# Pre-norm masked cross-attention with query and output projections and residual

A Trainium2 kernel in raw Bass, and a series of changes to it. Each change is traced through the code, then its result is given.

The kernel normalises `x`, projects it with `wq` into 16 steps of one head group and one batch each, attends over `ctx` under a mask, and adds the `wout` projection to `x`. Operands of the projections and scores are split into high and low float32r parts, and the score rows carry a mask row and two rows with the negated maximum, so one matmul feeds the exponential. In each step the tensor block forms scores, values and sums over eight key tiles, the scalar block takes exponentials into the four-slot ring `PR`, Pool adds probability tiles into `acc`, and the vector block finds later steps' maxima and inverts the sums. The region `R` holds in turn the transposed `x`, the stacked keys and queries, and the output weights. Every order between engines and DMAs comes from explicit semaphore counts.

## The inputs

The reference program's inputs, by name, type and shape:

~~~text
x: float32 [2, 512, 1024]
ctx_4096: float32 [2, 1024, 1024]
mask_BxS2_bf1: bool [2, 1024]
L0_xattn_Wq: float32 [1024, 1024]
L0_xattn_Wout: float32 [1024, 1024]
L0_xattn_ln_gamma: float32 [1024]
L0_xattn_ln_beta: float32 [1024]
~~~

## The kernel

This version passes the check below.

~~~python
import numpy as np
import concourse.bass as bass
from concourse import mybir
F32 = mybir.dt.float32
F32R = mybir.dt.float32r
BF16 = mybir.dt.bfloat16
U8 = mybir.dt.uint8
ALU = mybir.AluOpType
ACT = mybir.ActivationFunctionType
BATCH, S, HID = 2, 512, 1024
T = 1024
HD = 32
P = 128
HPG = P // HD
GROUPS = HID // P
STEPS = GROUPS * BATCH
TOK = BATCH * S
TOK_TILES = TOK // P
KCH = HID // P
TT = T // P
ST = S // P
RING = 4
MASK = 3 * HD
BIAS = MASK + 1
ROWS = BIAS + 2
SCALE = float(HD) ** -0.5
EPS = 1e-5
BIG = 1.75 * 2.0 ** 127
POOL_TILES = (0, 1, 2, 4, 5, 6)
ADDS = len(POOL_TILES) - 1
SUM_SLOT = 1
FIRST_DIRECT = min(set(range(TT)) - set(POOL_TILES))
DVE_T = 32
STACKED = 2 * HPG * 16
M_ITEMS = HPG * ST
WOUT_BLOCKS = HID // P
SUMS_AT = (2, 5, 7)
LAST_SUMS_AT = (2, 3, 4)
PROJECTED = [0, 2, 1, 3] + list(range(4, STEPS))
def keys(a):
    return [("keys", a, 0)]
def maxima(a, *items):
    return [("max", a, i) for i in items]
def wout(o):
    return [("wout", 0, o)]
def bias(a):
    return [("bias", a, 0)]
FIRST_STEP = [
    ([], []),
    ([], maxima(1, 0, 1)),
    (maxima(1, 2), maxima(1, 3, 4)),
    (maxima(1, 5), keys(2) + maxima(1, 6)),
    (maxima(1, 7), maxima(1, 8, 9)),
    (maxima(1, 10), maxima(1, 11, 12)),
    (maxima(1, 13), maxima(1, 14, 15)),
    (maxima(2, 0), bias(1) + maxima(2, 1, 2, 3)),
]
STEP = [
    ([], keys(2)),
    (maxima(1, 4), maxima(1, 5, 6)),
    ([], maxima(1, 7, 8)),
    ([], maxima(1, 9, 10)),
    (maxima(1, 11), maxima(1, 12, 13)),
    ([], maxima(1, 14, 15)),
    ([], maxima(2, 0) + bias(1)),
    (maxima(2, 1), maxima(2, 2, 3)),
]
def is_first(n):
    return isinstance(n, int) and n == 0
def items_of(n):
    items = [([i for i in with_01 if n + i[1] < STEPS], [i for i in with_23 if n + i[1] < STEPS])
             for with_01, with_23 in (FIRST_STEP if n == 0 else STEP)]
    if n == STEPS - 2:
        items[TT - 1] = (wout(0), wout(1))
    if n == STEPS - 1:
        items = [([], []) for _ in range(TT)]
        for o, tt in zip(range(2, WOUT_BLOCKS), (1, 2, 3, 5, 6, 7)):
            items[tt] = ([], wout(o))
    return items
def flat(items):
    return [i for slot in items for part in slot for i in part]
def vector_items(items):
    return len(flat(items))
def with_group(g, first, count):
    return [("wq", g + 1)] + [("max", i) for i in range(first, first + count)]
WITH_GROUP = [with_group(0, 0, 0), with_group(1, 0, 2), with_group(2, 2, 4), with_group(3, 6, 3), with_group(4, 9, 3),
              with_group(5, 12, 3), with_group(6, 15, 1), [("bias", 0), ("keys", 1)]]
ORDER = [("wq", 0), ("keys", 0)] + [i for items in WITH_GROUP for i in items]
BUFFER = {item: at % 2 for at, item in enumerate(ORDER)}
FIRST_PARITY = len(ORDER) % 2
BEFORE = 3 + M_ITEMS
BEFORE_1 = BEFORE + vector_items(FIRST_STEP)
PER_STEP = vector_items(STEP)
STEP_PARITY = (FIRST_PARITY + len(flat(FIRST_STEP))) % 2
def vector_freed(n):
    return BEFORE_1 + PER_STEP * (n - 1)
VECTOR_FREED_LAST = vector_freed(STEPS - 2) + vector_items(items_of(STEPS - 2))
VECTOR_FREED_ALL = VECTOR_FREED_LAST + vector_items(items_of(STEPS - 1))
LAST_PARITY = (STEP_PARITY + len(flat(items_of(STEPS - 2)))) % 2
def build(nc, x, ctx, mask, wq, wout, gamma, beta, out):
    def sb(name, shape, dt):
        return nc.alloc_sbuf_tensor(name, shape, dt)
    ident = sb("ident", [P, P], F32)
    ones = sb("ones", [P, HD], F32)
    QA = sb("QA", [P, STEPS, S], F32)
    R = sb("R", [P, RING * HPG * (T + S)], F32R)
    KSZ, QSZ = HPG * T, HPG * S
    q_at = {2: RING * KSZ, 3: RING * KSZ + QSZ, 1: RING * KSZ + 2 * QSZ, 0: RING * KSZ + 3 * QSZ}
    KS = [R[:, r * KSZ:(r + 1) * KSZ].rearrange("p (h t) -> p h t", h=HPG) for r in range(RING)]
    QS = [R[:, q_at[r]:q_at[r] + QSZ].rearrange("p (h s) -> p h s", h=HPG) for r in range(RING)]
    XTh = [R[:, at:at + KCH * S].rearrange("p (k s) -> p k s", k=KCH) for at in (KSZ, 3 * KSZ)]
    XTl = [R[:, at:at + KCH * S].rearrange("p (k s) -> p k s", k=KCH) for at in (2 * KSZ, q_at[2])]
    KTh = sb("KTh", [P, T], F32R)
    KTl = sb("KTl", [P, T], F32R)
    WTh = [KTh[:, :], R[:, q_at[1]:q_at[1] + HID]]
    WTl = [KTl[:, :], R[:, q_at[1] + HID:q_at[1] + 2 * HID]]
    WOh = [R[:, at:at + GROUPS * S].rearrange("p (g n) -> p g n", n=S) for at in (0, 2 * KSZ)]
    WOl = [R[:, at:at + GROUPS * S].rearrange("p (g n) -> p g n", n=S) for at in (KSZ, q_at[1])]
    AH = [at.rearrange("p (g n) -> p g n", g=GROUPS) for at in (R[:, q_at[2]:q_at[2] + HID], KTh[:, :])]
    AL = [at.rearrange("p (g n) -> p g n", g=GROUPS) for at in (R[:, q_at[2] + HID:q_at[2] + 2 * HID], KTl[:, :])]
    C = [sb(f"C{r}", [P, TT, P], F32) for r in range(RING)]
    WR = [C[i][:, :, :].rearrange("p a c -> p (a c)") for i in range(2)]
    YT = [C[3][:, 4 * i:4 * i + 4, :].rearrange("p a c -> p (a c)") for i in range(2)]
    PR = sb("PR", [P, RING, HPG, S], F32)
    XS = PR[:, :, :, :].rearrange("p a b c -> p (a b c)").rearrange("p (t c) -> p t c", t=TOK_TILES)
    acc = sb("acc", [P, HPG, S], F32)
    WS = [acc[:, 2 * g:2 * g + 2, :].rearrange("p a b -> p (a b)") for g in range(2)]
    QT = sb("QT", [P, 2, S], F32R)
    QTh, QTl = QT[:, 0, :], QT[:, 1, :]
    rsum = sb("rsum", [P, S], F32)
    rcol = sb("rcol", [P, S // DVE_T], F32)
    warm = sb("warm", [P, 1], F32)
    BTh = sb("BTh", [HPG, S], F32R)
    BTl = sb("BTl", [HPG, S], F32R)
    mx = sb("mx", [P, 2, (ST - 1) * HPG + P], F32)
    onesrow = QA[0:2, STEPS - 8:STEPS - 4, :]
    maskadd = QA[0:BATCH, STEPS - 4:STEPS - 2, :].rearrange("p n s -> p (n s)")
    maskrow = rsum[0:BATCH, 0:T // 4].bitcast(U8)
    SPARE = 100
    aux = sb("aux", [P, P], F32)
    cols = sb("cols", [P, P], F32)
    stats = sb("stats", [P, TOK_TILES, 2, 6], F32)
    mv = sb("mv", [P, TOK_TILES, 2], F32)
    veps = sb("veps", [P, TOK_TILES], F32)
    sd = sb("sd", [P, TOK_TILES], F32)
    rstd = sb("rstd", [P, TOK_TILES], F32)
    newt = sb("newt", [P, TOK_TILES], F32)
    nmr = sb("nmr", [P, TOK_TILES], F32)
    GAM, BET = 0, 32
    MX = [nc.alloc_psum_tensor(f"MX{i}", [P, T], F32) for i in range(2)]
    SX = [nc.alloc_psum_tensor(f"SX{i}", [P, S], F32) for i in range(2)]
    PV = nc.alloc_psum_tensor("PV", [P, S], F32)
    SM = nc.alloc_psum_tensor("SM", [P, S], F32)
    QP = [PV, SM]
    sem = nc.alloc_semaphore
    const_done = sem("const_done")
    aux_in, aux_t, cols_ready = sem("aux_in"), sem("aux_t"), sem("cols_ready")
    mask_in, mask_ready = sem("mask_in"), sem("mask_ready")
    onesrow_ready, rows_in = sem("onesrow_ready"), [sem(f"rows_in{r}") for r in range(RING)]
    x_in = [sem(f"x_in{t}") for t in range(TOK_TILES)]
    chain = sem("chain")
    var_ready, sd_ready, norm_ready, xn_ready = sem("var_ready"), sem("sd_ready"), sem("norm_ready"), sem("xn_ready")
    xt_ready, y_ready, xt_split = sem("xt_ready"), sem("y_ready"), sem("xt_split")
    w_in = [sem(f"w_in{g}") for g in range(2)]
    wt_ready, wt_hi, wt_lo, q_done, q_copied = sem("wt_ready"), sem("wt_hi"), sem("wt_lo"), sem("q_done"), sem("q_copied")
    c_in = [sem(f"c_in{r}") for r in range(RING)]
    kt_ready, kt_hi, kt_lo, qt_hi, qt_lo = sem("kt_ready"), sem("kt_hi"), sem("kt_lo"), sem("qt_hi"), sem("qt_lo")
    keys_in, queries_in = sem("keys_in"), sem("queries_in")
    m_ready, mx_freed, bt_ready, bt_hi, bt_lo = (
        sem("m_ready"), sem("mx_freed"), sem("bt_ready"), sem("bt_hi"), sem("bt_lo"))
    bias_in = sem("bias_in")
    sums_turned, recip_ready = sem("sums_turned"), sem("recip_ready")
    scores_ready, exp_done, tile_used, pool_used = sem("scores_ready"), sem("exp_done"), sem("tile_used"), sem("pool_used")
    gate = sem("gate")
    pv_done, pv_copied, sums_done, rsum_done, attn_done = (
        sem("pv_done"), sem("pv_copied"), sem("sums_done"), sem("rsum_done"), sem("attn_done"))
    wo_in = [sem(f"wo_in{g}") for g in range(2)]
    wo_ready, wo_hi = sem("wo_ready"), sem("wo_hi")
    xr_in = [sem(f"xr_in{q}") for q in range(2)]
    ah_done, al_done, o_ready, o_added = sem("ah_done"), sem("al_done"), sem("o_ready"), sem("o_added")
    out_in = [sem(f"out_in{q}") for q in range(2)]
    ctx_v = ctx.rearrange("b (t p) (g c) -> p b t g c", p=P, c=P)
    xt_v = x.rearrange("b (t p) c -> p (b t) c", p=P)
    out_v = out.rearrange("b (t p) c -> p (b t) c", p=P)
    wq_v = wq.rearrange("(g p) c -> p g c", p=P)
    wo_v = wout.rearrange("(g p) c -> p g c", p=P)
    QAt = QA[:, :, :].rearrange("p (g b) s -> p g (b s)", b=BATCH)
    FIRST_ROWS, LATER_ROWS = 16 * 5, 16 * 3
    LOOPS = STEPS // RING - 1
    APART = range(LOOPS * RING + 1, STEPS)
    with nc.Block() as block:
        @block.sync
        def _(sp):
            def load_values(r, b, g):
                sp.dma_start(C[r][:, :, :], ctx_v[:, b, :, bass.ds(g, 1), :].rearrange("p t a c -> p t (a c)")).then_inc(c_in[r], 16)
            def load_wq(par, g):
                sp.dma_start(WS[par], wq_v[:, bass.ds(g, 1), :].rearrange("p a c -> p (a c)")).then_inc(w_in[par], 16)
            for t in range(ST):
                sp.dma_start(XS[:, t, :], xt_v[:, t, :]).then_inc(x_in[t], 16)
            load_values(0, 0, 0)
            load_wq(0, 0)
            for t in range(ST, TOK_TILES):
                sp.dma_start(XS[:, t, :], xt_v[:, t, :]).then_inc(x_in[t], 16)
            load_wq(1, 1)
            load_values(1, 1, 0)
            load_values(2, 0, 1)
            def key_rows(r):
                for h in range(HPG):
                    own = slice(h * HD, (h + 1) * HD)
                    sp.dma_start(KS[r][0:2 * HD, h, :].bitcast(F32),
                                 KTh[own, :].bitcast(F32).unsqueeze(1).to_broadcast([HD, 2, T])).then_inc(keys_in, 16)
                    sp.dma_start(KS[r][2 * HD:3 * HD, h, :].bitcast(F32), KTl[own, :].bitcast(F32)).then_inc(keys_in, 16)
            def query_rows(r):
                for h in range(HPG):
                    own = slice(h * HD, (h + 1) * HD)
                    sp.dma_start(QS[r][0:2 * HD, h, :].bitcast(F32), QT[own, :, :].bitcast(F32)).then_inc(queries_in, 16)
                    sp.dma_start(QS[r][2 * HD:3 * HD, h, :].bitcast(F32), QTh[own, :].bitcast(F32)).then_inc(queries_in, 16)
            def keys_split(n):
                sp.wait_ge(kt_hi, n + 1)
                sp.wait_ge(kt_lo, n + 1)
            def queries_split(n):
                sp.wait_ge(qt_hi, n + 1)
                sp.wait_ge(qt_lo, n + 1)
            def stack(n, u):
                queries_split(n)
                keys_split(n)
                key_rows(u % RING)
                query_rows(u % RING)
            def bias_rows(n, u):
                r = u % RING
                sp.wait_ge(bt_lo, n + 1)
                sp.dma_start(QS[r][BIAS:BIAS + 1, :, :].bitcast(F32), BTh[:, :].bitcast(F32)).then_inc(bias_in, 16)
                sp.dma_start(QS[r][BIAS + 1:ROWS, :, :].bitcast(F32), BTl[:, :].bitcast(F32)).then_inc(bias_in, 16)
            def fixed_rows():
                sp.wait_ge(onesrow_ready, 1)
                sp.wait_ge(mask_ready, 1)
                for b, row in enumerate((MASK, SPARE)):
                    sp.dma_start(KS[0][row:row + 1, :, :].bitcast(F32),
                                 maskadd[b:b + 1, :].unsqueeze(1).to_broadcast([1, HPG, T])).then_inc(rows_in[0], 16)
                sp.dma_start(QS[0][MASK:BIAS, :, :].bitcast(F32), onesrow[0:1, :, :]).then_inc(rows_in[0], 16)
                for half in range(2):
                    hs = slice(2 * half, 2 * half + 2)
                    sp.dma_start(KS[0][BIAS:ROWS, hs, :].rearrange("p h t -> p (h t)").bitcast(F32),
                                 onesrow.rearrange("p n s -> p (n s)")).then_inc(rows_in[0], 16)
            def later_rows(r):
                row = (MASK, SPARE)[r % BATCH]
                sp.dma_start(KS[r][MASK:BIAS, :, :].bitcast(F32), KS[0][row:row + 1, :, :].bitcast(F32)).then_inc(rows_in[r], 16)
                sp.dma_start(KS[r][BIAS:ROWS, :, :].bitcast(F32), KS[0][BIAS:ROWS, :, :].bitcast(F32)).then_inc(rows_in[r], 16)
                sp.dma_start(QS[r][MASK:BIAS, :, :].bitcast(F32), QS[0][MASK:BIAS, :, :].bitcast(F32)).then_inc(rows_in[r], 16)
            def next_wq(par, g):
                sp.wait_ge(wt_ready, g + 1)
                load_wq(par, g + 2)
            keys_split(0)
            key_rows(0)
            fixed_rows()
            next_wq(0, 0)
            next_wq(1, 1)
            queries_split(0)
            query_rows(0)
            with sp.Fori(1, GROUPS // 2 - 1) as i:
                for g in range(2):
                    next_wq(g, 2 * i + g)
            bias_rows(0, 0)
            sp.wait_ge(q_done, BATCH * GROUPS - 1)
            keys_split(1)
            key_rows(1)
            queries_split(1)
            sp.wait_ge(q_done, BATCH * GROUPS)
            query_rows(1)
            sp.wait_ge(rows_in[0], FIRST_ROWS)
            for r in range(1, RING):
                later_rows(r)
            load_values(3, 1, 1)
            stack(2, 2)
            bias_rows(1, 1)
            def step(n, u, g, values, stacks, bias):
                if values:
                    sp.wait_ge(pv_done, n)
                    load_values((u + 3) % RING, (u + 3) % BATCH, g)
                if stacks:
                    stack(n + 2, u + 2)
                if bias:
                    bias_rows(n + 1, u + 1)
            with sp.Fori(0, LOOPS) as j:
                for u in range(1, RING + 1):
                    step(RING * j + u, u, 2 * j + (u + 3) // BATCH, True, True, True)
            for n in APART:
                if n == STEPS - 2:
                    for g in range(2):
                        sp.wait_ge(pv_done, n - 1 + g)
                        sp.dma_start(WR[g], wo_v[:, g, :]).then_inc(wo_in[g], 16)
                step(n, n % RING, (n + 3) // BATCH, n + 3 < STEPS, n + 2 < STEPS, n + 1 < STEPS)
            with sp.Fori(0, WOUT_BLOCKS // 2 - 1) as i:
                for g in range(2):
                    sp.wait_ge(wo_ready, 2 * i + g + 1)
                    sp.dma_start(WR[g], wo_v[:, bass.ds(2 * i + g + 2, 1), :].rearrange("p a c -> p (a c)")).then_inc(wo_in[g], 16)
            sp.wait_ge(sums_done, STEPS)
            for q in range(2):
                sp.dma_start(XS[:, q, :], xt_v[:, q, :]).then_inc(xr_in[q], 16)
            def store(t, q):
                sp.wait_ge(o_added, 2 * t + 2)
                sp.dma_start(out_v[:, bass.ds(t, 1), :].rearrange("p a c -> p (a c)"), XS[:, 2 + q, :]).then_inc(out_in[q], 16)
            with sp.Fori(0, TOK_TILES // 2 - 1) as i:
                for q in range(2):
                    t = 2 * i + q
                    store(t, q)
                    sp.dma_start(XS[:, q, :], xt_v[:, bass.ds(t + 2, 1), :].rearrange("p a c -> p (a c)")).then_inc(xr_in[q], 16)
            store(TOK_TILES - 2, 0)
            for half in range(2):
                cs = slice(half * S, (half + 1) * S)
                sp.wait_ge(o_added, 2 * TOK_TILES - 1 + half)
                sp.dma_start(out_v[:, TOK_TILES - 1, cs], XS[:, 3, cs]).then_inc(out_in[1], 16)
            sp.wait_ge(out_in[0], 16 * TOK_TILES // 2)
            sp.wait_ge(out_in[1], 16 * (TOK_TILES // 2 + 1))
        @block.gpsimd
        def _(pool):
            pool.sem_inc(attn_done, 1)
            nc.gpsimd.memset(aux[:, :], 0.0).then_inc(const_done, 1)
            nc.gpsimd.memset(ident[:, :], 0.0).then_inc(const_done, 1)
            nc.gpsimd.memset(ones[:, :], 1.0).then_inc(const_done, 1)
            pool.wait_ge(const_done, 3)
            nc.gpsimd.affine_select(out=ident[:, :], in_=ident[:, :], compare_op=ALU.not_equal, fill=1.0,
                                    base=0, pattern=[[-1, P]], channel_multiplier=1).then_inc(const_done, 1)
            nc.gpsimd.memset(mx[:, :, :], 0.0).then_inc(const_done, 1)
            nc.gpsimd.memset(onesrow, 1.0).then_inc(onesrow_ready, 1)
            pool.sem_inc(pool_used, ADDS)
            def normalise(n):
                pool.wait_ge(pv_copied, n + 1)
                pool.wait_ge(rsum_done, n + 1)
                pool.sem_inc(gate, 1)
                at = QA[:, bass.ds(n, 1), :].rearrange("p a s -> p (a s)")
                nc.gpsimd.tensor_tensor(at, at, rsum[:, :], ALU.mult).then_inc(attn_done, 1)
            def add_probs(n, k):
                first, tt = POOL_TILES[0], POOL_TILES[k + 1]
                if k == 0:
                    if not is_first(n):
                        pool.wait_ge(sums_done, n)
                else:
                    pool.wait_ge(pool_used, ADDS * n + ADDS + k)
                pool.wait_ge(exp_done, 2 + TT * HPG * n + HPG * (tt + 1))
                a = PR[:, first % RING, :, :] if k == 0 else acc[:, :, :]
                nc.gpsimd.tensor_tensor(acc[:, :, :], a, PR[:, tt % RING, :, :], ALU.add).then_inc(pool_used, 1)
            def step(n, last=False):
                for k in range(ADDS):
                    add_probs(n, k)
                    if last and k == ADDS - 2:
                        normalise(n - 1)
                if not is_first(n) and not last:
                    normalise(n - 1)
            step(0)
            with pool.Fori(0, LOOPS) as j:
                for u in range(1, RING + 1):
                    step(RING * j + u)
            for n in APART:
                step(n, n == STEPS - 1)
            normalise(STEPS - 1)
        @block.scalar
        def _(act):
            act.wait_ge(const_done, 1)
            act.dma_start(aux[GAM:GAM + KCH, :], gamma.rearrange("(k p) -> k p", p=P)).then_inc(aux_in, 16)
            act.dma_start(aux[BET:BET + KCH, :], beta.rearrange("(k p) -> k p", p=P)).then_inc(aux_in, 16)
            act.dma_start(maskrow, mask).then_inc(mask_in, 16)
            def deviations(b):
                act.wait_ge(var_ready, b + 1)
                ts = slice(b * ST, (b + 1) * ST)
                nc.scalar.activation(sd[:, ts], veps[:, ts], ACT.Sqrt).then_inc(sd_ready, 1)
            def normalised(t):
                act.wait_ge(norm_ready, t // ST + 1)
                nc.scalar.activation(XS[:, t, :], XS[:, t, :], ACT.Identity, scale=rstd[:, t:t + 1],
                                     bias=nmr[:, t:t + 1]).then_inc(xn_ready, 1)
            def scaled(i):
                k = i % KCH
                act.wait_ge(xt_ready, i + 1)
                if i >= 2:
                    act.wait_ge(xt_split, i - 1)
                nc.scalar.activation(YT[i % 2], SX[i % 2][:, :], ACT.Identity, scale=cols[:, GAM + k:GAM + k + 1],
                                     bias=cols[:, BET + k:BET + k + 1]).then_inc(y_ready, 1)
            def key_high(n, par):
                act.wait_ge(kt_ready, n + 1)
                if not is_first(n):
                    act.wait_ge(keys_in, STACKED * n)
                nc.scalar.activation(KTh[:, :], MX[par][:, :], ACT.Copy).then_inc(kt_hi, 1)
            deviations(0)
            for t in range(ST):
                normalised(t)
            key_high(0, BUFFER["keys", 0])
            act.wait_ge(cols_ready, 1)
            scaled(0)
            deviations(1)
            for i in range(1, KCH):
                scaled(i)
                if i % 2:
                    normalised(ST + i // 2)
            def wt_high(g):
                act.wait_ge(wt_ready, g + 1)
                nc.scalar.activation(WTh[g % 2], MX[BUFFER["wq", g]][:, :], ACT.Copy).then_inc(wt_hi, 1)
            def q_copy(n, step_of):
                act.wait_ge(q_done, n + 1)
                nc.scalar.activation(QA[:, step_of, :], QP[step_of % BATCH][:, :], ACT.Copy).then_inc(q_copied, 1)
            def bias_high(n, par):
                act.wait_ge(bt_ready, n + 1)
                if not is_first(n):
                    act.wait_ge(bias_in, 32 * n)
                nc.scalar.activation(BTh[:, :], MX[par][0:HPG, 0:S], ACT.Copy).then_inc(bt_hi, 1)
            act.sem_inc(q_copied, 2)
            act.wait_ge(rows_in[0], FIRST_ROWS)
            act.wait_ge(keys_in, STACKED)
            wt_high(0)
            scaled(KCH)
            scaled(KCH + 1)
            wt_high(1)
            for i in range(KCH + 2, 2 * KCH):
                scaled(i)
            for n, step_of in enumerate(PROJECTED[:2 * BATCH]):
                if n == 2 * BATCH - 1:
                    act.wait_ge(q_done, 2 * BATCH - 1)
                    wt_high(2)
                q_copy(n, step_of)
            for g in range(2, GROUPS):
                if g + 1 < GROUPS:
                    act.wait_ge(q_done, BATCH * g)
                    wt_high(g + 1)
                else:
                    bias_high(0, BUFFER["bias", 0])
                    act.wait_ge(q_done, BATCH * g)
                    nc.scalar.activation(warm[:, :], cols[:, 0:1], ACT.Exp)
                    key_high(1, BUFFER["keys", 1])
                for b in range(BATCH):
                    q_copy(BATCH * g + b, BATCH * g + b)
            def exps(n, u, tt, pair):
                for h in (2 * pair, 2 * pair + 1):
                    q = TT * HPG * n + HPG * tt + h
                    if h == 0:
                        act.wait_ge(tile_used, TT * n + tt + 1)
                        old, m = (tt - RING, n) if tt >= RING else (tt + RING, n - 1)
                        if old in POOL_TILES:
                            act.wait_ge(pool_used, ADDS * m + ADDS + max(POOL_TILES.index(old), 1))
                    act.wait_ge(scores_ready, q + 1)
                    nc.scalar.activation(PR[:, tt % RING, h, :], SX[h % 2][:, :], ACT.Exp, scale=SCALE).then_inc(exp_done, 1)
            act.sem_inc(exp_done, 2)
            def pv_copy(n):
                act.wait_ge(pv_done, n + 1)
                nc.scalar.activation(QA[:, bass.ds(n, 1), :].rearrange("p a s -> p (a s)"), PV[:, :], ACT.Copy).then_inc(pv_copied, 1)
            def high_and_bias(n, items, at):
                for kind, a, i in items:
                    if kind == "keys":
                        key_high(n + a, at % 2)
                    if kind == "bias":
                        bias_high(n + a, at % 2)
                    at += 1
                return at
            def step(n, u, items, at, first=False):
                for tt in range(TT):
                    exps(n, u, tt, 0)
                    if tt == 0 and not first:
                        pv_copy(n - 1)
                    at = high_and_bias(n, items[tt][0], at)
                    exps(n, u, tt, 1)
                    at = high_and_bias(n, items[tt][1], at)
            step(0, 0, FIRST_STEP, FIRST_PARITY, first=True)
            with act.Fori(0, LOOPS) as j:
                for u in range(1, RING + 1):
                    step(RING * j + u, u, STEP, STEP_PARITY)
            for n in APART:
                step(n, n % RING, items_of(n), STEP_PARITY)
            pv_copy(STEPS - 1)
        @block.vector
        def _(dve):
            links = [0]
            def link(ins):
                links[0] += 1
                ins.then_inc(chain, 1)
                dve.wait_ge(chain, links[0])
            def statistics(b):
                ts = slice(b * ST, (b + 1) * ST)
                for t in range(b * ST, (b + 1) * ST):
                    dve.wait_ge(x_in[t], 16)
                    for half in range(2):
                        ins = nc.vector.bn_stats(stats[:, t, half, :], XS[:, t, half * S:(half + 1) * S])
                link(ins)
                for t in range(b * ST, (b + 1) * ST):
                    ins = nc.vector.bn_aggr(mv[:, t, :], stats[:, t, :, :].rearrange("p a b -> p (a b)"))
                link(ins)
                nc.vector.tensor_scalar(veps[:, ts], mv[:, ts, 1], EPS, None, ALU.add).then_inc(var_ready, 1)
            def norm_factors(b):
                ts = slice(b * ST, (b + 1) * ST)
                dve.wait_ge(sd_ready, b + 1)
                link(nc.vector.reciprocal(rstd[:, ts], sd[:, ts]))
                link(nc.vector.tensor_tensor(newt[:, ts], rstd[:, ts], rstd[:, ts], ALU.mult))
                link(nc.vector.tensor_tensor(newt[:, ts], newt[:, ts], veps[:, ts], ALU.mult))
                link(nc.vector.tensor_scalar(newt[:, ts], newt[:, ts], -0.5, 1.5, ALU.mult, ALU.add))
                link(nc.vector.tensor_tensor(rstd[:, ts], rstd[:, ts], newt[:, ts], ALU.mult))
                nc.vector.scalar_tensor_tensor(nmr[:, ts], mv[:, ts, 0], -1.0, rstd[:, ts], ALU.mult, ALU.mult).then_inc(norm_ready, 1)
            def split_x(i):
                b, k = divmod(i, KCH)
                dve.wait_ge(y_ready, i + 1)
                link(nc.vector.tensor_copy(XTh[b][:, k, :], YT[i % 2]))
                nc.vector.tensor_tensor(XTl[b][:, k, :], YT[i % 2], XTh[b][:, k, :].bitcast(F32), ALU.subtract).then_inc(xt_split, 1)
            def key_low(n, par):
                dve.wait_ge(kt_hi, n + 1)
                nc.vector.tensor_tensor(KTl[:, :], MX[par][:, :], KTh[:, :].bitcast(F32), ALU.subtract).then_inc(kt_lo, 1)
                dve.wait_ge(kt_lo, n + 1)
                dve.sem_inc(mx_freed, 1)
            def w_low(g):
                dve.wait_ge(wt_hi, g + 1)
                nc.vector.tensor_tensor(WTl[g % 2], MX[BUFFER["wq", g]][:, :], WTh[g % 2].bitcast(F32), ALU.subtract).then_inc(wt_lo, 1)
            statistics(0)
            norm_factors(0)
            dve.wait_ge(mask_in, 16)
            nc.vector.tensor_scalar(maskadd, maskrow, BIG, -BIG, ALU.mult, ALU.add).then_inc(mask_ready, 1)
            dve.wait_ge(aux_t, 1)
            nc.vector.tensor_copy(cols[:, :], SM[:, 0:P]).then_inc(cols_ready, 1)
            statistics(1)
            key_low(0, BUFFER["keys", 0])
            norm_factors(1)
            for i in range(KCH):
                split_x(i)
            w_low(0)
            split_x(KCH)
            split_x(KCH + 1)
            w_low(1)
            for i in range(KCH + 2, 2 * KCH):
                split_x(i)
            def split_queries(n):
                if not is_first(n):
                    dve.wait_ge(queries_in, STACKED * n)
                q = QA[:, bass.ds(n, 1), :].rearrange("p a s -> p (a s)")
                nc.vector.tensor_copy(QTh, q).then_inc(qt_hi, 1)
                dve.wait_ge(qt_hi, n + 1)
                nc.vector.tensor_tensor(QTl, q, QTh.bitcast(F32), ALU.subtract).then_inc(qt_lo, 1)
            def maximum(n, u, i, par):
                h, st = divmod(i, ST)
                c = st * HPG + h
                dve.wait_ge(m_ready, M_ITEMS * n + i + 1)
                nc.vector.tensor_reduce(mx[:, u % 2, c:c + 1], MX[par][:, :], mybir.AxisListType.X, ALU.max,
                                        negate=True).then_inc(mx_freed, 1)
            def bias_low(n, par):
                dve.wait_ge(bt_hi, n + 1)
                nc.vector.tensor_tensor(BTl[:, :], MX[par][0:HPG, 0:S], BTh[:, :].bitcast(F32), ALU.subtract).then_inc(bt_lo, 1)
                dve.wait_ge(bt_lo, n + 1)
                dve.sem_inc(mx_freed, 1)
            def invert_sums(n, part):
                if part == 0:
                    dve.wait_ge(sums_done, n + 1)
                    dve.wait_ge(attn_done, 1 + n)
                    nc.vector.transpose(rsum[:, :], SM[:, :]).then_inc(sums_turned, 1)
                if part == 1:
                    dve.wait_ge(sums_turned, n + 1)
                    nc.vector.reciprocal(rcol[:, :], rsum[:, :].rearrange("p (b i) -> p b i", i=DVE_T)[:, :, 0]).then_inc(recip_ready, 1)
                if part == 2:
                    dve.wait_ge(recip_ready, n + 1)
                    nc.vector.transpose(rsum[:, :].rearrange("p (b i) -> p b i", i=DVE_T),
                                        rcol[:, :].unsqueeze(2).to_broadcast([P, S // DVE_T, DVE_T])).then_inc(rsum_done, 1)
            dve.wait_ge(q_copied, 2 + 1)
            split_queries(0)
            for g in range(1, GROUPS):
                for item in WITH_GROUP[g]:
                    if item[0] == "wq":
                        w_low(item[1])
                    if item[0] == "max":
                        maximum(0, 0, item[1], BUFFER[item])
                if g == GROUPS - 4:
                    split_queries(1)
            bias_low(0, BUFFER["bias", 0])
            key_low(1, BUFFER["keys", 1])
            def wout_parts(o, par):
                half, n = divmod(o * P, S)
                src = MX[par][:, :].rearrange("p (g n) -> p g n", n=P)
                dve.wait_ge(wo_ready, o + 1)
                nc.vector.tensor_copy(WOh[half][:, :, n:n + P], src).then_inc(wo_hi, 1)
                dve.wait_ge(wo_hi, o + 1)
                nc.vector.tensor_tensor(WOl[half][:, :, n:n + P], src, WOh[half][:, :, n:n + P].bitcast(F32),
                                        ALU.subtract).then_inc(mx_freed, 1)
            def step(n, u, items, at, sums_at=SUMS_AT, first=False):
                for tt in range(TT):
                    if tt in sums_at and not first:
                        invert_sums(n - 1, sums_at.index(tt))
                    for kind, a, i in items[tt][0] + items[tt][1]:
                        if kind == "keys":
                            if a == 2:
                                split_queries(n + a)
                            key_low(n + a, at % 2)
                        if kind == "bias":
                            bias_low(n + a, at % 2)
                        if kind == "wout":
                            wout_parts(i, at % 2)
                        if kind == "max":
                            maximum(n + a, u + a, i, at % 2)
                        at += 1
            step(0, 0, FIRST_STEP, FIRST_PARITY, first=True)
            with dve.Fori(0, LOOPS) as j:
                for u in range(1, RING + 1):
                    n = RING * j + u
                    step(n, u, STEP, STEP_PARITY)
            for n in APART[:-1]:
                step(n, n % RING, items_of(n), STEP_PARITY)
            n = STEPS - 1
            step(n, n % RING, items_of(n), LAST_PARITY, LAST_SUMS_AT)
            def split_attn(t, q):
                src = QAt[:, :, bass.ds(t * P, P)]
                nc.vector.tensor_copy(AH[q][:, :, :], src).then_inc(ah_done, 1)
                dve.wait_ge(ah_done, t + 1)
                nc.vector.tensor_tensor(AL[q][:, :, :], src, AH[q][:, :, :].bitcast(F32), ALU.subtract).then_inc(al_done, 1)
            def add_residual(t, i, q, stored=True):
                dve.wait_ge(xr_in[q], 16 * (i + 1))
                if stored:
                    dve.wait_ge(out_in[q], 16 * i)
                for half in range(2):
                    dve.wait_ge(o_ready, 2 * t + half + 1)
                    cs = slice(half * S, (half + 1) * S)
                    nc.vector.tensor_tensor(XS[:, 2 + q, cs], XS[:, q, cs], MX[q][:, cs], ALU.add).then_inc(o_added, 1)
            dve.wait_ge(attn_done, STEPS)
            split_attn(0, 0)
            split_attn(1, 1)
            for part in range(3):
                invert_sums(STEPS - 1, part)
            for q in range(2):
                add_residual(q, 0, q, stored=False)
                split_attn(q + 2, q)
            dve.wait_ge(attn_done, 1 + STEPS)
            with dve.Fori(1, TOK_TILES // 2 - 1) as i:
                for q in range(2):
                    add_residual(2 * i + q, i, q)
                    split_attn(2 * i + q + 2, q)
            for q in range(2):
                add_residual(TOK_TILES - 2 + q, TOK_TILES // 2 - 1, q)
        @block.tensor
        def _(pe):
            pe.wait_ge(const_done, 5)
            def wt_transposes(g):
                pe.wait_ge(w_in[g % 2], 16 * (g // 2 + 1))
                for k in range(KCH):
                    ins = nc.tensor.transpose(MX[BUFFER["wq", g]][:, k * P:(k + 1) * P], WS[g % 2][:, k * P:(k + 1) * P], ident[:, :])
                ins.then_inc(wt_ready, 1)
            def keys_item(n, u, par, loads):
                pe.wait_ge(c_in[u % RING], 16 * loads)
                for t in range(TT):
                    ins = nc.tensor.transpose(MX[par][:, t * P:(t + 1) * P], C[u % RING][:, t, :], ident[:, :])
                ins.then_inc(kt_ready, 1)
            pe.wait_ge(aux_in, 32)
            nc.tensor.transpose(SM[:, 0:P], aux[:, :], ident[:, :]).then_inc(aux_t, 1)
            keys_item(0, 0, BUFFER["keys", 0], 1)
            def transpose_x(i):
                b, k = divmod(i, KCH)
                pe.wait_ge(xn_ready, (b + 1) * ST)
                if i >= 2:
                    pe.wait_ge(y_ready, i - 1)
                for t in range(ST):
                    ins = nc.tensor.transpose(SX[i % 2][:, t * P:(t + 1) * P], XS[:, b * ST + t, k * P:(k + 1) * P], ident[:, :])
                ins.then_inc(xt_ready, 1)
            def project(g, b, chunks=range(KCH)):
                ops = [(WTh, XTh), (WTl, XTh), (WTh, XTl)]
                for k in chunks:
                    for o, (w, v) in enumerate(ops):
                        ins = nc.tensor.matmul(QP[b][:, :], w[g % 2][:, k * P:(k + 1) * P], v[b][:, k, :],
                                               start=(k == 0 and o == 0), stop=(k == KCH - 1 and o == 2))
                if KCH - 1 in chunks:
                    ins.then_inc(q_done, 1)
            wt_transposes(0)
            for i in range(KCH + 2):
                transpose_x(i)
            pe.wait_ge(wt_lo, 1)
            wt_transposes(1)
            pe.wait_ge(xt_split, KCH)
            for k in range(KCH):
                if k >= 2:
                    transpose_x(KCH + k)
                project(0, 0, [k])
            pe.wait_ge(wt_lo, 2)
            pe.wait_ge(q_copied, 2 + 1)
            project(1, 0)
            pe.wait_ge(xt_split, BATCH * KCH)
            project(0, 1)
            def max_item(n, u, i, par):
                h, st = divmod(i, ST)
                if i == 0:
                    pe.wait_ge(keys_in, STACKED * (n + 1))
                    pe.wait_ge(queries_in, STACKED * (n + 1))
                for half in range(2):
                    cs = slice(half * S, (half + 1) * S)
                    ins = nc.tensor.matmul(MX[par][:, cs], QS[u % RING][0:BIAS, h, st * P:(st + 1) * P],
                                           KS[u % RING][0:BIAS, h, cs], start=True, stop=True)
                ins.then_inc(m_ready, 1)
            def bias_item(n, u, par):
                for st in range(ST):
                    ins = nc.tensor.transpose(MX[par][:, st * P:(st + 1) * P], mx[:, u % 2, st * HPG:st * HPG + P], ident[:, :])
                ins.then_inc(bt_ready, 1)
            def wout_item(o, par):
                pe.wait_ge(wo_in[o % 2], 16 * (o // 2 + 1))
                for k in range(KCH):
                    ins = nc.tensor.transpose(MX[par][:, k * P:(k + 1) * P], WR[o % 2][:, k * P:(k + 1) * P], ident[:, :])
                ins.then_inc(wo_ready, 1)
            def scores(n, u, tt, h):
                q = TT * HPG * n + HPG * tt + h
                if tt == 0 and h == 0:
                    pe.wait_ge(bias_in, 32 * (n + 1))
                pe.wait_ge(exp_done, q + 1)
                nc.tensor.matmul(SX[h % 2][:, :], KS[u % RING][0:ROWS, h, tt * P:(tt + 1) * P], QS[u % RING][0:ROWS, h, :],
                                 start=True, stop=True).then_inc(scores_ready, 1)
            def sum_probs(tile, start, stop):
                for h in range(HPG):
                    ins = nc.tensor.matmul(SM[h * HD:(h + 1) * HD, :], ones[:, :], tile(h), start=start, stop=stop,
                                           skip_group_check=True)
                return ins
            def values(n, u, tt):
                pe.wait_ge(exp_done, 2 + TT * HPG * n + HPG * (tt + 1))
                if tt == 0 and not is_first(n):
                    pe.wait_ge(pv_copied, n)
                for h in range(HPG):
                    ins = nc.tensor.matmul(PV[h * HD:(h + 1) * HD, :], C[u % RING][:, tt, h * HD:(h + 1) * HD],
                                           PR[:, tt % RING, h, :], start=(tt == 0), stop=(tt == TT - 1), skip_group_check=True)
                if tt == TT - 1:
                    ins.then_inc(pv_done, 1)
                if tt in POOL_TILES:
                    ins.then_inc(tile_used, 1)
            def direct_sum(n, tt):
                if tt not in POOL_TILES:
                    if tt == FIRST_DIRECT:
                        if not is_first(n):
                            pe.wait_ge(sums_turned, n)
                        ins = sum_probs(lambda h: PR[:, tt % RING, h, :], True, False)
                    else:
                        ins = sum_probs(lambda h: PR[:, tt % RING, h, :], False, False)
                    ins.then_inc(tile_used, 1)
            def last_sum(n):
                pe.wait_ge(pool_used, ADDS * n + 2 * ADDS)
                sum_probs(lambda h: acc[:, h, :], False, True).then_inc(sums_done, 1)
            def before_step_0(at):
                kind, i = ORDER[at]
                old, o = ORDER[at - 2]
                if old == "wq":
                    pe.wait_ge(wt_lo, o + 1)
                elif old == "keys":
                    pe.wait_ge(mx_freed, 1)
                elif old == "max":
                    pe.wait_ge(mx_freed, 1 + o + 1)
                if kind == "wq":
                    wt_transposes(i)
                elif kind == "max":
                    max_item(0, 0, i, at % 2)
                elif kind == "keys":
                    keys_item(i, i, at % 2, 1)
                else:
                    pe.wait_ge(mx_freed, 1 + M_ITEMS)
                    bias_item(0, 0, at % 2)
            at = 2 + len(WITH_GROUP[0])
            pe.wait_ge(rows_in[0], FIRST_ROWS)
            for g in range(1, GROUPS):
                end = at + len(WITH_GROUP[g])
                pe.wait_ge(wt_lo, g + 1)
                before_step_0(at)
                if g == GROUPS - 1:
                    at += 1
                    before_step_0(at)
                if g > 1:
                    pe.wait_ge(q_copied, 2 * g + 1)
                    project(g, 0)
                middle = (at + 1 + end + 1) // 2
                for i in range(at + 1, middle):
                    before_step_0(i)
                pe.wait_ge(q_copied, 2 * g + 2 if g > 1 else 2 * g + 3)
                project(g, 1)
                for i in range(middle, end):
                    before_step_0(i)
                at = end
            pe.sem_inc(tile_used, RING)
            def step(n, u, items, at, loads, freed, first=False):
                last_kind = None
                for tt in range(TT):
                    def mx_item(kind, a, i):
                        nonlocal at, freed, last_kind
                        pe.wait_ge(mx_freed, freed - (kind != "bias" or last_kind != ("max", M_ITEMS - 1)))
                        if kind == "keys":
                            keys_item(n + a, u + a, at % 2, loads)
                        elif kind == "bias":
                            bias_item(n + a, u + a, at % 2)
                        elif kind == "wout":
                            wout_item(i, at % 2)
                        else:
                            if first and i == 0:
                                pe.wait_ge(rows_in[a], LATER_ROWS)
                            max_item(n + a, u + a, i, at % 2)
                        at += 1
                        freed = freed + 1
                        last_kind = (kind, i)
                    scores(n, u, tt, 0)
                    scores(n, u, tt, 1)
                    with_01, with_23 = items[tt]
                    if tt >= 1:
                        values(n, u, tt - 1)
                    elif not first:
                        values(n - 1, u + RING - 1, TT - 1)
                    for item in with_01:
                        mx_item(*item)
                    scores(n, u, tt, 2)
                    scores(n, u, tt, 3)
                    for item in with_23[:1]:
                        mx_item(*item)
                    if tt >= 1:
                        direct_sum(n, tt - 1)
                    elif not first:
                        direct_sum(n - 1, TT - 1)
                    if tt == SUM_SLOT and not first:
                        last_sum(n - 1)
                    for item in with_23[1:]:
                        mx_item(*item)
            step(0, 0, FIRST_STEP, FIRST_PARITY, 1, BEFORE, first=True)
            pe.wait_ge(rows_in[RING - 1], LATER_ROWS)
            with pe.Fori(0, LOOPS) as j:
                for u in range(1, RING + 1):
                    n = RING * j + u
                    step(n, u, STEP, STEP_PARITY, j + 1 + (u + 2) // RING, vector_freed(n))
            for n in APART[:-1]:
                step(n, n % RING, items_of(n), STEP_PARITY, (n + 2) // RING + 1, vector_freed(n))
            n = STEPS - 1
            step(n, n % RING, items_of(n), LAST_PARITY, None, VECTOR_FREED_LAST)
            values(n, n % RING, TT - 1)
            direct_sum(n, TT - 1)
            def project_out(q, half):
                cs = slice(half * S, (half + 1) * S)
                ops = [(AH, WOh), (AL, WOh), (AH, WOl)]
                for g in range(GROUPS):
                    for o, (a, w) in enumerate(ops):
                        ins = nc.tensor.matmul(MX[q][:, cs], a[q][:, g, :], w[half][:, g, :],
                                               start=(g == 0 and o == 0), stop=(g == GROUPS - 1 and o == 2))
                ins.then_inc(o_ready, 1)
            pe.wait_ge(mx_freed, VECTOR_FREED_ALL - 1)
            pe.wait_ge(al_done, 1)
            project_out(0, 0)
            last_sum(STEPS - 1)
            pe.wait_ge(mx_freed, VECTOR_FREED_ALL)
            project_out(0, 1)
            pe.wait_ge(al_done, 2)
            project_out(1, 0)
            project_out(1, 1)
            with pe.Fori(1, TOK_TILES // 2) as i:
                for q in range(2):
                    pe.wait_ge(al_done, 2 * i + q + 1)
                    project_out(q, 0)
                    project_out(q, 1)
_INS = ["x", "ctx_4096", "mask_BxS2_bf1", "L0_xattn_Wq", "L0_xattn_Wout", "L0_xattn_ln_gamma", "L0_xattn_ln_beta"]
def kernel(**inputs):
    import numpy as _np
    import concourse.bacc as _bacc
    from concourse import mybir as _mybir
    from concourse.bass_utils import run_bass_kernel_spmd as _run
    nc = _bacc.Bacc("TRN2", target_bir_lowering=False, num_devices=1)
    arrays, args = {}, []
    for name in _INS:
        a = _np.ascontiguousarray(inputs[name])
        if a.dtype == _np.bool_:
            a = a.view(_np.uint8)
        arrays[f"in_{name}"] = a
        args.append(nc.dram_tensor(f"in_{name}", a.shape, _mybir.dt.from_np(a.dtype), kind="ExternalInput").ap())
    out = nc.dram_tensor("out_0", (BATCH, S, HID), F32, kind="ExternalOutput").ap()
    build(nc, *args, out)
    r = _run(nc, [arrays], core_ids=[0])
    return r.results[0]["out_0"]
~~~

## The check

Each version is built for the chip and then run in the instruction-level simulator with its race detector on. The run must end, and the outputs must be finite and agree with the reference within bounds. A version can fail by a data race (a PSUM bank conflict among them), a semaphore race, a deadlock, NaN or inf, wrong values, a read of memory that it has not written, or a refusal by the build. The simulator fills memory that was never written with NaN and refuses most reads of bytes that still belong to an earlier tile.

## Change 1, to the kernel above

~~~diff
--- before.py
+++ after.py
@@ -24,6 +24,7 @@
 BIAS = MASK + 1
 ROWS = BIAS + 2
 SCALE = float(HD) ** -0.5
+W_IN = [1, 0] + [g % 2 for g in range(2, GROUPS)]
 EPS = 1e-5
 BIG = 1.75 * 2.0 ** 127
 POOL_TILES = (0, 1, 2, 4, 5, 6)
@@ -36,7 +37,7 @@
 WOUT_BLOCKS = HID // P
 SUMS_AT = (2, 5, 7)
 LAST_SUMS_AT = (2, 3, 4)
-PROJECTED = [0, 2, 1, 3] + list(range(4, STEPS))
+PROJECTED = [0, 2, 3, 1] + list(range(4, STEPS))
 def keys(a):
     return [("keys", a, 0)]
 def maxima(a, *items):
@@ -222,9 +223,9 @@
                 sp.wait_ge(qt_hi, n + 1)
                 sp.wait_ge(qt_lo, n + 1)
             def stack(n, u):
-                queries_split(n)
                 keys_split(n)
                 key_rows(u % RING)
+                queries_split(n)
                 query_rows(u % RING)
             def bias_rows(n, u):
                 r = u % RING
@@ -383,17 +384,18 @@
             deviations(0)
             for t in range(ST):
                 normalised(t)
+            def wt_high(g):
+                act.wait_ge(wt_ready, g + 1)
+                nc.scalar.activation(WTh[W_IN[g]], MX[BUFFER["wq", g]][:, :], ACT.Copy).then_inc(wt_hi, 1)
             key_high(0, BUFFER["keys", 0])
             act.wait_ge(cols_ready, 1)
             scaled(0)
+            wt_high(0)
             deviations(1)
             for i in range(1, KCH):
                 scaled(i)
                 if i % 2:
                     normalised(ST + i // 2)
-            def wt_high(g):
-                act.wait_ge(wt_ready, g + 1)
-                nc.scalar.activation(WTh[g % 2], MX[BUFFER["wq", g]][:, :], ACT.Copy).then_inc(wt_hi, 1)
             def q_copy(n, step_of):
                 act.wait_ge(q_done, n + 1)
                 nc.scalar.activation(QA[:, step_of, :], QP[step_of % BATCH][:, :], ACT.Copy).then_inc(q_copied, 1)
@@ -403,19 +405,19 @@
                     act.wait_ge(bias_in, 32 * n)
                 nc.scalar.activation(BTh[:, :], MX[par][0:HPG, 0:S], ACT.Copy).then_inc(bt_hi, 1)
             act.sem_inc(q_copied, 2)
-            act.wait_ge(rows_in[0], FIRST_ROWS)
             act.wait_ge(keys_in, STACKED)
-            wt_high(0)
+            wt_high(1)
             scaled(KCH)
             scaled(KCH + 1)
-            wt_high(1)
+            q_copy(0, PROJECTED[0])
             for i in range(KCH + 2, 2 * KCH):
                 scaled(i)
-            for n, step_of in enumerate(PROJECTED[:2 * BATCH]):
+            for n in range(1, 2 * BATCH):
                 if n == 2 * BATCH - 1:
                     act.wait_ge(q_done, 2 * BATCH - 1)
                     wt_high(2)
-                q_copy(n, step_of)
+                q_copy(n, PROJECTED[n])
+            act.wait_ge(rows_in[0], FIRST_ROWS)
             for g in range(2, GROUPS):
                 if g + 1 < GROUPS:
                     act.wait_ge(q_done, BATCH * g)
@@ -503,7 +505,7 @@
                 dve.sem_inc(mx_freed, 1)
             def w_low(g):
                 dve.wait_ge(wt_hi, g + 1)
-                nc.vector.tensor_tensor(WTl[g % 2], MX[BUFFER["wq", g]][:, :], WTh[g % 2].bitcast(F32), ALU.subtract).then_inc(wt_lo, 1)
+                nc.vector.tensor_tensor(WTl[W_IN[g]], MX[BUFFER["wq", g]][:, :], WTh[W_IN[g]].bitcast(F32), ALU.subtract).then_inc(wt_lo, 1)
             statistics(0)
             norm_factors(0)
             dve.wait_ge(mask_in, 16)
@@ -513,13 +515,12 @@
             statistics(1)
             key_low(0, BUFFER["keys", 0])
             norm_factors(1)
-            for i in range(KCH):
+            split_x(0)
+            w_low(0)
+            for i in range(1, KCH):
                 split_x(i)
-            w_low(0)
-            split_x(KCH)
-            split_x(KCH + 1)
             w_low(1)
-            for i in range(KCH + 2, 2 * KCH):
+            for i in range(KCH, 2 * KCH):
                 split_x(i)
             def split_queries(n):
                 if not is_first(n):
@@ -652,25 +653,32 @@
                 ops = [(WTh, XTh), (WTl, XTh), (WTh, XTl)]
                 for k in chunks:
                     for o, (w, v) in enumerate(ops):
-                        ins = nc.tensor.matmul(QP[b][:, :], w[g % 2][:, k * P:(k + 1) * P], v[b][:, k, :],
+                        ins = nc.tensor.matmul(QP[b][:, :], w[W_IN[g]][:, k * P:(k + 1) * P], v[b][:, k, :],
                                                start=(k == 0 and o == 0), stop=(k == KCH - 1 and o == 2))
                 if KCH - 1 in chunks:
                     ins.then_inc(q_done, 1)
             wt_transposes(0)
-            for i in range(KCH + 2):
-                transpose_x(i)
+            transpose_x(0)
+            transpose_x(1)
             pe.wait_ge(wt_lo, 1)
-            wt_transposes(1)
-            pe.wait_ge(xt_split, KCH)
             for k in range(KCH):
-                if k >= 2:
-                    transpose_x(KCH + k)
+                if k == KCH // 2:
+                    wt_transposes(1)
+                if k + 2 < KCH:
+                    transpose_x(k + 2)
+                pe.wait_ge(xt_split, k + 1)
                 project(0, 0, [k])
+                if k + 2 >= KCH:
+                    transpose_x(k + 2)
             pe.wait_ge(wt_lo, 2)
             pe.wait_ge(q_copied, 2 + 1)
-            project(1, 0)
-            pe.wait_ge(xt_split, BATCH * KCH)
-            project(0, 1)
+            for k in range(KCH):
+                if k + 2 < KCH:
+                    transpose_x(KCH + k + 2)
+                project(1, 0, [k])
+            for k in range(KCH):
+                pe.wait_ge(xt_split, KCH + k + 1)
+                project(1, 1, [k])
             def max_item(n, u, i, par):
                 h, st = divmod(i, ST)
                 if i == 0:
@@ -759,7 +767,7 @@
                 for i in range(at + 1, middle):
                     before_step_0(i)
                 pe.wait_ge(q_copied, 2 * g + 2 if g > 1 else 2 * g + 3)
-                project(g, 1)
+                project(g if g > 1 else 0, 1)
                 for i in range(middle, end):
                     before_step_0(i)
                 at = end
~~~

The prologue places the `wq` groups through `W_IN`, splits group 0 earlier, interleaves `transpose_x` with `project` chunk by chunk, reorders `PROJECTED`, moves the scalar block's `rows_in[0]` wait, and stacks keys before queries. Two things are to be checked: whether `wt_high(2)` overwrites `WTh[0]` only after every group 1 projection has read it, and whether the waits on `q_copied`, `xt_ready` and `xt_split` form no cycle.

`W_IN` is `[1, 0, 0, 1, 0, 1, 0, 1]`: group 0 lies in `WTh[1]`, groups 1 and 2 in `WTh[0]`. The tensor block projects (0, 0), (1, 0), (1, 1), (0, 1), which are steps 0, 2, 3, 1, as `PROJECTED` lists. Matmuls complete in program order (the Trainium skill, "TensorE: Matmul & The Clock Gate"), so the `q_done` count of 3 before `wt_high(2)` means that both group 1 projections have read `WTh[0]`. `wt_high(3)` asks for 4, past group 0's last read.

Before `pe.wait_ge(q_copied, 2 + 1)` the tensor block issues `transpose_x(0)` to `transpose_x(9)`. `scaled(KCH)` and `scaled(KCH + 1)` need `xt_ready` 9 and 10 and `xt_split` 7 and 8, all available. `q_copy(0, PROJECTED[0])` then needs `q_done` 1, from chunk 7, and lifts `q_copied` from 2 to 3. Transposes 10 to 15 follow and precede the `xt_split` waits of `project(1, 1, [k])`. No cycle exists.

The `rows_in[0]` wait still precedes `q_copy(8, 8)`, the first to overwrite `onesrow`.

Verdict: it passes the check.

Result: the version passed the check.

## Change 2, on top of change 1

~~~diff
--- before.py
+++ after.py
@@ -223,9 +223,9 @@
                 sp.wait_ge(qt_hi, n + 1)
                 sp.wait_ge(qt_lo, n + 1)
             def stack(n, u):
+                queries_split(n)
                 keys_split(n)
                 key_rows(u % RING)
-                queries_split(n)
                 query_rows(u % RING)
             def bias_rows(n, u):
                 r = u % RING
@@ -407,16 +407,13 @@
             act.sem_inc(q_copied, 2)
             act.wait_ge(keys_in, STACKED)
             wt_high(1)
-            scaled(KCH)
-            scaled(KCH + 1)
-            q_copy(0, PROJECTED[0])
-            for i in range(KCH + 2, 2 * KCH):
+            for i in range(KCH, 2 * KCH):
                 scaled(i)
-            for n in range(1, 2 * BATCH):
+            for n, step_of in enumerate(PROJECTED[:2 * BATCH]):
                 if n == 2 * BATCH - 1:
                     act.wait_ge(q_done, 2 * BATCH - 1)
                     wt_high(2)
-                q_copy(n, PROJECTED[n])
+                q_copy(n, step_of)
             act.wait_ge(rows_in[0], FIRST_ROWS)
             for g in range(2, GROUPS):
                 if g + 1 < GROUPS:
~~~

In the scalar block the first `q_copy` moves behind all the `scaled` calls of the second batch, and `stack` again waits for the queries before it stacks the keys. Two things are to be checked: whether `stack` can wait on `queries_split(n)` first without blocking what produces those queries, and whether every `scaled(i)` can get its `xt_ready` before the tensor block's `q_copied` wait is met.

In the vector block a `keys` item with `a == 2` runs `split_queries(n + a)` before `key_low(n + a)`. Apart from the `qt_hi` that it raises itself, `split_queries` waits only for `queries_in` at `STACKED * n`, the rows of earlier stacks. Nothing that raises `qt_hi` or `qt_lo` needs this stack's key rows, so `queries_split(n)` in front blocks nothing.

The tensor block issues `transpose_x(0)` and `transpose_x(1)`, then 2 to 7, then 8 and 9 at `k` 6 and 7, and stops at `pe.wait_ge(q_copied, 2 + 1)`. `transpose_x(10)` stands in the loop behind that wait, so `xt_ready` is 10. `act.sem_inc(q_copied, 2)` leaves `q_copied` at 2, and only a `q_copy` adds more.

The scalar block runs `scaled(8)` and `scaled(9)`. `scaled(10)` waits for `xt_ready` 11, and the first `q_copy` stands behind `scaled(15)`. So the scalar block waits for a transpose, the transpose waits for `q_copied` 3, and that waits for the scalar block. The vector block stands at `split_x(10)`, which wants `y_ready` 11 and has 10. The circle is closed.

Verdict: it deadlocks.

Result: the version deadlocked.

~~~text
DeadlockException: Deadlock detected!
simulate(): machine quiescent with 18 timeline(s) still parked — deadlock:
  core 0 I-2112: parked on SemWait { wait: SyncWait { sync_type: semaphore, id: 125, ant_name: Some("y_ready"), wait_mode: sem_ge_imm, wait_value: Some(11), wait_reg: None }, receive_overhead_ns: 7 }
  core 0 I-2114: parked on DeviceAcquire { device: Engine { engine: DVE, component: WAIT_STAGE }, role: OTHER, parts: DeviceParts { mask: 65535, mode: 0 } }
  core 0 I-2116: parked on DeviceAcquire { device: Engine { engine: DVE, component: WAIT_STAGE }, role: OTHER, parts: DeviceParts { mask: 65535, mode: 0 } }
  core 0 I-2118: parked on DeviceAcquire { device: Engine { engine: DVE, component: WAIT_STAGE }, role: OTHER, parts: DeviceParts { mask: 65535, mode: 0 } }
[cut]
~~~

## Change 3, on top of change 1

~~~diff
--- before.py
+++ after.py
@@ -223,9 +223,9 @@
                 sp.wait_ge(qt_hi, n + 1)
                 sp.wait_ge(qt_lo, n + 1)
             def stack(n, u):
+                queries_split(n)
                 keys_split(n)
                 key_rows(u % RING)
-                queries_split(n)
                 query_rows(u % RING)
             def bias_rows(n, u):
                 r = u % RING
@@ -344,8 +344,12 @@
             def step(n, last=False):
                 for k in range(ADDS):
                     add_probs(n, k)
-                    if last and k == ADDS - 2:
+                    if last and k == ADDS - 4:
                         normalise(n - 1)
+                    if last and k == ADDS - 3:
+                        pool.wait_ge(ah_done, 1)
+                        nc.gpsimd.tensor_tensor(AL[0][:, :, :], QAt[:, :, 0:P], AH[0][:, :, :].bitcast(F32),
+                                                ALU.subtract).then_inc(al_done, 1)
                 if not is_first(n) and not last:
                     normalise(n - 1)
             step(0)
@@ -451,6 +455,9 @@
                         bias_high(n + a, at % 2)
                     at += 1
                 return at
+            def first_attn_high():
+                act.wait_ge(attn_done, STEPS)
+                nc.scalar.activation(AH[0][:, :, :], QAt[:, :, 0:P], ACT.Copy).then_inc(ah_done, 1)
             def step(n, u, items, at, first=False):
                 for tt in range(TT):
                     exps(n, u, tt, 0)
@@ -459,6 +466,8 @@
                     at = high_and_bias(n, items[tt][0], at)
                     exps(n, u, tt, 1)
                     at = high_and_bias(n, items[tt][1], at)
+                    if isinstance(n, int) and n == STEPS - 1 and tt == TT // 2:
+                        first_attn_high()
             step(0, 0, FIRST_STEP, FIRST_PARITY, first=True)
             with act.Fori(0, LOOPS) as j:
                 for u in range(1, RING + 1):
@@ -610,8 +619,7 @@
                     dve.wait_ge(o_ready, 2 * t + half + 1)
                     cs = slice(half * S, (half + 1) * S)
                     nc.vector.tensor_tensor(XS[:, 2 + q, cs], XS[:, q, cs], MX[q][:, cs], ALU.add).then_inc(o_added, 1)
-            dve.wait_ge(attn_done, STEPS)
-            split_attn(0, 0)
+            dve.wait_ge(al_done, 1)
             split_attn(1, 1)
             for part in range(3):
                 invert_sums(STEPS - 1, part)
@@ -835,9 +843,9 @@
             pe.wait_ge(mx_freed, VECTOR_FREED_ALL - 1)
             pe.wait_ge(al_done, 1)
             project_out(0, 0)
-            last_sum(STEPS - 1)
             pe.wait_ge(mx_freed, VECTOR_FREED_ALL)
             project_out(0, 1)
+            last_sum(STEPS - 1)
             pe.wait_ge(al_done, 2)
             project_out(1, 0)
             project_out(1, 1)
~~~

The first output tile's split moves from the vector block to the scalar block (`AH[0]`) and Pool (`AL[0]`) inside the last step, with `normalise` earlier, `last_sum` later, and `stack` waiting for queries first. Two things are to be checked: whether the waits on `rsum_done`, `attn_done`, `ah_done` and `pool_used` form no cycle, and whether all reads of `QS[2]` finish before `AH[0]` and `AL[0]` overwrite it.

In step 15 Pool's first two adds need tiles up to 2, and the first also `sums_done` 15 from `last_sum(14)` in the tensor block's slot 1; then comes `normalise(14)`. It needs `pv_copied` 15, from the scalar block's slot 0, and `rsum_done` 15, from the vector block's slots 2 to 4. Ahead of the last part stand `wout` blocks 2 to 4, issued by the tensor block in slots 1 to 3. `attn_done` becomes 1 + 15 = 16, which `first_attn_high` awaits after tile 4. Exponentials up to tile 4 need `pool_used` 81 at most, given by `add_probs(15, 0)`. Pool's third add needs tile 4; then `ah_done` 1 frees `AL[0]`. The vector block waits for `al_done` 1 before raising it to 2, and `last_sum(15)` needs neither step 15's `invert_sums` nor `split_attn`. No cycle exists.

`AH[0]` and `AL[0]`, 1,024 elements each, fill `QS[2]`. Step 14 uses it last: maxima in steps 12 and 13, scores up to number 480. The scalar block has by then waited for `scores_ready` 500, and matmuls complete in program order, so those reads are over. `AL[0]` follows through `ah_done`.

Verdict: it passes the check.

Result: the version passed the check.
